# Reordered prologue: first loads on one queue, early x/w3/xg work moved forward, eps set on VectorE

A Trainium2 kernel in raw Bass, reviewed for correctness before it was run.

## The reference

~~~python
import numpy as np
import jax
import jax.numpy as jnp
def _softmax(x, axis=-1):
    return jax.nn.softmax(x, axis=axis)
def _gelu(x):
    return jax.nn.gelu(x, approximate=True)
def _silu(x):
    return jax.nn.silu(x)
def _sigmoid(x):
    return jax.nn.sigmoid(x)
def _layernorm(x, axis=-1, eps=1e-05):
    m = jnp.mean(x, axis=axis, keepdims=True)
    v = jnp.var(x, axis=axis, keepdims=True)
    return (x - m) / jnp.sqrt(v + eps)
def _scatter_add(tgt, idx, src, axis=0):
    return tgt.at[idx].add(src)
def _segment_sum(src, seg, n):
    return jax.ops.segment_sum(src, seg, n)
kernel_name = 'mk_adj_preln_d1_adj_r2_12aef9'
def setup_inputs(seed: int=0):
    np.random.seed(seed)
    _w = jnp.asarray
    def _rec_inputs():
        import jax
        import jax.numpy as jnp
        _gk = jax.random.key(seed)
        x = -0.0002928 + 1 * jax.random.normal(jax.random.fold_in(_gk, 1), (4096, 256), jnp.float32)
        _a = jax.random.bernoulli(jax.random.fold_in(_gk, 2), 0.000488281, (4096, 4096))
        _a = jnp.logical_or(_a, jnp.eye(4096, dtype=bool))
        _af = _a.astype(jnp.float32)
        _af = _af * jax.random.uniform(jax.random.fold_in(_gk, 3), (4096, 4096), jnp.float32, 0.05, 1)
        adj = _af
        return (x, adj)
    x, adj = _rec_inputs()
    def _L0_gnn_setup():
        import jax, jax.numpy as jnp
        import numpy as np
        N = 4096
        IN_F = 256
        NFEAT = 256
        OUT_F = 256
        key = jax.random.key(seed)
        k1, k2, k3, k4, k5 = jax.random.split(key, 5)
        stdv = 1.0 / np.sqrt(OUT_F)
        return {'input': jax.random.normal(k1, (N, IN_F), dtype=jnp.float32), 'adj': jax.random.uniform(k2, (N, N), dtype=jnp.float32), 'x': jax.random.normal(k3, (N, NFEAT), dtype=jnp.float32), 'weight': jax.random.uniform(k4, (IN_F + N + NFEAT, OUT_F), minval=-stdv, maxval=stdv, dtype=jnp.float32), 'bias': jax.random.uniform(k5, (OUT_F,), minval=-stdv, maxval=stdv, dtype=jnp.float32)}
    _L0_gnn_all = _L0_gnn_setup()
    _L0_gnn_in = {k: v for k, v in _L0_gnn_all.items() if k in ('x', 'weight', 'bias')}
    del _L0_gnn_all
    return {'x': x, 'adj': adj, 'L0_gnn_x': _L0_gnn_in['x'], 'L0_gnn_weight': _L0_gnn_in['weight'], 'L0_gnn_bias': _L0_gnn_in['bias']}
def reference(x, adj, L0_gnn_x, L0_gnn_weight, L0_gnn_bias):
    import jax
    import jax.numpy as jnp
    def _L0_gnn_ref(input, adj, x, weight, bias):
        import jax, jax.numpy as jnp
        import numpy as np
        N = 4096
        IN_F = 256
        NFEAT = 256
        OUT_F = 256
        support = jnp.concatenate((adj @ input, adj, x), axis=1)
        return support @ weight + bias
    h = jnp.maximum(_layernorm(x, axis=-1), 0.0)
    x = x + _L0_gnn_ref(h, adj, L0_gnn_x, L0_gnn_weight, L0_gnn_bias)
    return x
_drawn_inputs = setup_inputs
def setup_inputs(seed=0):
    import zlib
    import numpy as np
    out = dict(_drawn_inputs(seed))
    spreads = {}
    factors = {}
    for name, (base, spread) in spreads.items():
        noise = np.random.default_rng([zlib.crc32(name.encode()), seed]).standard_normal(out[name].shape)
        drawn = base * np.exp(spread * noise) if base else spread * noise
        out[name] = jnp.asarray(drawn.astype(out[name].dtype))
    for name, factor in factors.items():
        out[name] = (out[name] * factor).astype(out[name].dtype)
    return out
~~~

## The kernel before

This version passed the check below.

~~~python
import concourse.bass as bass
from concourse import mybir
from contextlib import ExitStack
P = 128
N = 4096
F = 256
FC = F // P
KT = N // P
TPC = 2
CHUNKS = KT // TPC
TPG = 4
ROWS = TPG * P
GROUPS = N // ROWS
RING = 4
ITER = CHUNKS // RING
EPS = 1e-5
assert ITER == TPG
def build(nc, x, adj, xg, w1, w2, w3, bias, out):
    f32 = mybir.dt.float32
    f32r = mybir.dt.float32r
    ALU = mybir.AluOpType
    ACT = mybir.ActivationFunctionType
    ctx = ExitStack()
    with ctx:
        def sb(name, shape, dt=f32):
            return ctx.enter_context(nc.sbuf_tensor(name, shape, dt))
        def sem(name):
            return ctx.enter_context(nc.semaphore(name))
        V = sb("V", [P, KT + FC, 2, F], f32r)
        X = sb("X", [P, KT, F])
        raw = sb("raw", [P, RING, TPC, ROWS])
        aH = sb("aH", [P, RING, TPC, ROWS], f32r)
        aL = sb("aL", [P, RING, TPC, ROWS], f32r)
        xgraw = sb("xgraw", [P, FC, ROWS])
        xgH = sb("xgH", [P, FC, ROWS], f32r)
        xgL = sb("xgL", [P, FC, ROWS], f32r)
        w2s = sb("w2s", [P, RING, TPC, F])
        w1raw = sb("w1raw", [P, FC, F])
        w3raw = sb("w3raw", [P, FC, F])
        w1H = sb("w1H", [P, FC, F], f32r)
        w1L = sb("w1L", [P, FC, F], f32r)
        bias_all = sb("bias_all", [P, F])
        ident = sb("ident", [P, P])
        eps = sb("eps", [P, 1])
        bn = sb("bn", [P, 2, TPC, 6])
        mv = sb("mv", [P, 2, TPC, 2])
        sd = sb("sd", [P, 2, TPC])
        r0 = sb("r0", [P, 2, TPC])
        nwt = sb("nwt", [P, 2, 5, TPC])
        rstd = sb("rstd", [P, 2, TPC])
        nmr = sb("nmr", [P, 2, TPC])
        xn = sb("xn", [P, 2, TPC, F])
        hH = sb("hH", [P, 2, FC, TPC * P], f32r)
        hL = sb("hL", [P, 2, FC, TPC * P], f32r)
        vf = sb("vf", [P, 2, TPC, F])
        outs = sb("outs", [P, TPG, F])
        acc = ctx.enter_context(nc.psum_tensor("acc", [P, 2 * TPG, 2, F], f32))
        hT = [acc[:, 4 + b, :, :] for b in range(2)]
        vP = [acc[:, 6 + b, :, :] for b in range(2)]
        w1_loaded, w3_loaded = sem("w1_loaded"), sem("w3_loaded")
        bias_loaded = sem("bias_loaded")
        x_first = [sem(f"x_first{i}") for i in range(RING)]
        x_loaded = [sem(f"x_loaded{i}") for i in range(RING)]
        w2_loaded = [sem(f"w2_loaded{i}") for i in range(RING)]
        adj_loaded = [sem(f"adj_loaded{i}") for i in range(RING)]
        xg_loaded = sem("xg_loaded")
        ident_zero, ident_ready, eps_ready = sem("ident_zero"), sem("ident_ready"), sem("eps_ready")
        bn_ready, mv_ready = sem("bn_ready"), sem("mv_ready")
        sd_ready, r0_ready = sem("sd_ready"), sem("r0_ready")
        newton, rstd_ready = sem("newton"), sem("rstd_ready")
        xn_ready, hT_ready = sem("xn_ready"), sem("hT_ready")
        hH_ready, h_ready = sem("hH_ready"), sem("h_ready")
        vP_ready, vf_ready = sem("vP_ready"), sem("vf_ready")
        vH_ready, v_ready = sem("vH_ready"), sem("v_ready")
        w1H_ready, w1_ready = sem("w1H_ready"), sem("w1_ready")
        w3H_ready, w3_ready = sem("w3H_ready"), sem("w3_ready")
        xgH_ready, xg_ready, xg_used = sem("xgH_ready"), sem("xg_ready"), sem("xg_used")
        aH_ready, a_ready = sem("aH_ready"), sem("a_ready")
        tile_summed = sem("tile_summed")
        biased, half_added, evacuated = sem("biased"), sem("half_added"), sem("evacuated")
        out_stored, tail_stored = sem("out_stored"), sem("tail_stored")
        block = ctx.enter_context(nc.Block())
        def inside(i, last):
            return not isinstance(i, int) or 0 <= i < last
        def later(i, first):
            return not isinstance(i, int) or i >= first
        def at(i, step):
            return isinstance(i, int) and i == step
        def chunk_load(n, slot):
            return (n + (RING - slot)) * (16 // RING)
        LEAD = 4
        def steps(eng, step):
            for t in range(-LEAD, 0):
                step(t, t % RING)
            with eng.Fori(0, ITER - 1) as i:
                for u in range(RING):
                    step(i * RING + u, u)
            for t in range(CHUNKS - RING, CHUNKS):
                step(t, t % RING)
        def groups(eng, group):
            group(1, 1)
            with eng.Fori(0, (GROUPS - 2) // 2) as pair:
                group(pair * 2 + 2, 0)
                group(pair * 2 + 3, 1)
        @block.sync
        def _(sp):
            def load_adj(g, c, slot):
                sp.dma_start(raw[:, slot], adj[g, c]).then_inc(adj_loaded[slot], 16)
            def load_w2(s, slot):
                sp.dma_start(w2s[:, slot], w2[:, bass.ds(s * TPC, TPC), :]).then_inc(w2_loaded[slot], 16)
            sp.dma_start(X[:, 0:TPC, :], x[:, 0:TPC, :]).then_inc(x_first[0], 16)
            sp.dma_start(xgraw[:], xg[0]).then_inc(xg_loaded, 16)
            for s in range(RING):
                load_w2(s, s)
                load_adj(0, s, s)
            with sp.Fori(1, ITER) as i:
                for u in range(RING):
                    c = i * RING + u
                    sp.wait_ge(vf_ready, c - (RING - 1))
                    load_w2(c, u)
                    sp.wait_ge(a_ready, c - (RING - 1))
                    load_adj(0, c, u)
            with sp.Fori(1, GROUPS) as g:
                sp.wait_ge(xg_ready, g)
                sp.dma_start(xgraw[:], xg[g]).then_inc(xg_loaded, 16)
                with sp.Fori(0, ITER) as i:
                    for u in range(RING):
                        sp.wait_ge(a_ready, g * CHUNKS + i * RING + (u - (RING - 1)))
                        load_adj(g, i * RING + u, u)
            for j in range(TPG):
                sp.wait_ge(evacuated, (GROUPS - 1) * TPG + j + 1)
                sp.dma_start(out[GROUPS - 1, :, j, :], outs[:, j, :]).then_inc(tail_stored, 16)
            sp.wait_ge(tail_stored, 16 * TPG)
        @block.gpsimd
        def _(pool):
            nc.gpsimd.memset(ident[:], 0.0).then_inc(ident_zero, 1)
            nc.gpsimd.memset(eps[:], EPS).then_inc(eps_ready, 1)
            pool.wait_ge(ident_zero, 1)
            nc.gpsimd.affine_select(out=ident[:], in_=ident[:], compare_op=ALU.not_equal, fill=1.0, base=0,
                                    pattern=[[-1, P]], channel_multiplier=1).then_inc(ident_ready, 1)
            def step(t, u):
                s = t + LEAD
                b = u % 2
                if not inside(s, CHUNKS):
                    return
                var, mean = mv[:, b, :, 1], mv[:, b, :, 0]
                half, r15, negmean, sq, cube = (nwt[:, b, k, :] for k in range(5))
                r = r0[:, b]
                pool.wait_ge(r0_ready, s + 1)
                if later(s, 2):
                    pool.wait_ge(xn_ready, s - 1)
                nc.gpsimd.tensor_tensor(sq, r, r, ALU.mult).then_inc(newton, 1)
                nc.gpsimd.tensor_scalar(half, var, EPS, -0.5, ALU.add, ALU.mult).then_inc(newton, 1)
                nc.gpsimd.tensor_scalar(r15, r, 1.5, 1.0, ALU.mult, ALU.mult).then_inc(newton, 1)
                nc.gpsimd.tensor_scalar(negmean, mean, -1.0, 1.0, ALU.mult, ALU.mult).then_inc(newton, 1)
                pool.wait_ge(newton, s * 7 + 4)
                nc.gpsimd.tensor_tensor(sq, sq, half, ALU.mult).then_inc(newton, 1)
                pool.wait_ge(newton, s * 7 + 5)
                nc.gpsimd.tensor_tensor(cube, sq, r, ALU.mult).then_inc(newton, 1)
                pool.wait_ge(newton, s * 7 + 6)
                nc.gpsimd.tensor_tensor(rstd[:, b], cube, r15, ALU.add).then_inc(newton, 1)
                pool.wait_ge(newton, s * 7 + 7)
                nc.gpsimd.tensor_tensor(nmr[:, b], negmean, rstd[:, b], ALU.mult).then_inc(rstd_ready, 1)
                if inside(s + RING, CHUNKS):
                    load_x(s + RING, u)
            def load_x(s, slot):
                pool.dma_start(X[:, bass.ds(s * TPC, TPC), :], x[:, bass.ds(s * TPC, TPC), :])\
                    .then_inc(x_loaded[slot], 16)
            for t in range(-LEAD, 0):
                step(t, t % RING)
            with pool.Fori(0, ITER - 2) as i:
                for u in range(RING):
                    step(i * RING + u, u)
            for t in range(CHUNKS - 2 * RING, CHUNKS - RING):
                step(t, t % RING)
            pool.wait_ge(xn_ready, CHUNKS)
            pool.wait_ge(bias_loaded, 16)
            with pool.Fori(0, GROUPS - 1) as g:
                with pool.Fori(0, TPG) as j:
                    tile = X[:, bass.ds(g * TPG + j, 1), :]
                    nc.gpsimd.tensor_tensor(tile, tile, bias_all[:].rearrange("p (a f) -> p a f", a=1),
                                            ALU.add).then_inc(biased, 1)
                pool.wait_ge(evacuated, g * TPG + TPG)
                pool.dma_start(out[g], outs[:]).then_inc(out_stored, 16)
            for j in range(TPG):
                tile = X[:, (GROUPS - 1) * TPG + j, :]
                nc.gpsimd.tensor_tensor(tile, tile, bias_all[:], ALU.add).then_inc(biased, 1)
            pool.wait_ge(out_stored, 16 * (GROUPS - 1))
        @block.scalar
        def _(act):
            act.dma_start(w1raw[:], w1).then_inc(w1_loaded, 16)
            for s in range(1, RING):
                act.dma_start(X[:, s * TPC:(s + 1) * TPC, :], x[:, s * TPC:(s + 1) * TPC, :])\
                    .then_inc(x_first[s], 16)
            act.dma_start(w3raw[:], w3).then_inc(w3_loaded, 16)
            act.dma_start(bias_all[:], bias.to_broadcast([P, F])).then_inc(bias_loaded, 16)
            def split_high(n, slot):
                act.wait_ge(adj_loaded[slot], chunk_load(n, slot))
                act.wait_ge(tile_summed, n * TPG + TPG)
                nc.scalar.activation(aH[:, slot], raw[:, slot], ACT.Copy).then_inc(aH_ready, 1)
            def split_xg_high(g):
                act.wait_ge(xg_loaded, g * 16 + 16)
                if later(g, 1):
                    act.wait_ge(xg_used, g)
                nc.scalar.activation(xgH[:], xgraw[:], ACT.Copy).then_inc(xgH_ready, 1)
            def step(t, u):
                if at(t, -3):
                    act.wait_ge(w1_loaded, 16)
                    nc.scalar.activation(w1H[:], w1raw[:], ACT.Copy).then_inc(w1H_ready, 1)
                    act.wait_ge(w3_loaded, 16)
                    nc.scalar.activation(V[:, KT:KT + FC, 0, :], w3raw[:], ACT.Copy).then_inc(w3H_ready, 1)
                if inside(t + 2, CHUNKS):
                    s, b = t + 2, u % 2
                    act.wait_ge(hT_ready, s + 1)
                    if later(s, 2):
                        act.wait_ge(vP_ready, s - 1)
                    nc.scalar.activation(hH[:, b], hT[b], ACT.Relu).then_inc(hH_ready, 1)
                if inside(t + 1, CHUNKS):
                    s, b = t + 1, (u + 1) % 2
                    act.wait_ge(vf_ready, s + 1)
                    nc.scalar.activation(V[:, bass.ds(s * TPC, TPC), 0, :], vf[:, b], ACT.Copy)\
                        .then_inc(vH_ready, 1)
                if at(t, -3):
                    split_xg_high(0)
                if inside(t + 3, CHUNKS):
                    split_high(t + 3, (u + 3) % RING)
                if inside(t + 3, CHUNKS):
                    s, b = t + 3, (u + 3) % 2
                    act.wait_ge(rstd_ready, s + 1)
                    if later(s, 2):
                        act.wait_ge(hT_ready, s - 1)
                    for k in range(TPC):
                        last = nc.scalar.activation(xn[:, b, k, :], X[:, bass.ds(s * TPC + k, 1), :], ACT.Identity,
                                                    bias=nmr[:, b, k:k + 1], scale=rstd[:, b, k:k + 1])
                    last.then_inc(xn_ready, 1)
                if inside(t + LEAD, CHUNKS):
                    s, b = t + LEAD, u % 2
                    act.wait_ge(mv_ready, s + 1)
                    if later(s, 2):
                        act.wait_ge(r0_ready, s - 1)
                    nc.scalar.activation(sd[:, b], mv[:, b, :, 1], ACT.Sqrt, bias=eps[:]).then_inc(sd_ready, 1)
            def group(g, par):
                split_xg_high(g)
                with act.Fori(0, ITER) as i:
                    for u in range(RING):
                        split_high(g * CHUNKS + i * RING + u, u)
            act.wait_ge(eps_ready, 1)
            steps(act, step)
            groups(act, group)
        @block.vector
        def _(dve):
            nc.vector.memset(outs[:], 0.0).then_inc(tile_summed, RING * TPG)
            def split_low(n, slot):
                dve.wait_ge(aH_ready, n + 1)
                nc.vector.tensor_tensor(aL[:, slot], raw[:, slot], aH[:, slot].bitcast(f32), ALU.subtract)\
                    .then_inc(a_ready, 1)
            def split_xg_low(g):
                dve.wait_ge(xgH_ready, g + 1)
                nc.vector.tensor_tensor(xgL[:], xgraw[:], xgH[:].bitcast(f32), ALU.subtract).then_inc(xg_ready, 1)
            def evacuate(e, par, j):
                tile = X[:, bass.ds(e * TPG + j, 1), :]
                o = outs[:, bass.ds(j, 1), :]
                if later(e, 1):
                    dve.wait_ge(out_stored, e * 16)
                dve.wait_ge(biased, e * TPG + j + 1)
                dve.wait_ge(tile_summed, e * (CHUNKS * TPG) + ((RING + CHUNKS - 1) * TPG + 1) + j)
                nc.vector.tensor_tensor(o, acc[:, bass.ds(par * TPG + j, 1), 1, :], tile, ALU.add)\
                    .then_inc(half_added, 1)
                dve.wait_ge(half_added, e * TPG + j + 1)
                nc.vector.tensor_tensor(o, acc[:, bass.ds(par * TPG + j, 1), 0, :], o, ALU.add)\
                    .then_inc(evacuated, 1)
            def step(t, u):
                if inside(t + LEAD, CHUNKS):
                    s, b = t + LEAD, u % 2
                    if later(s, 2):
                        dve.wait_ge(rstd_ready, s - 1)
                    if later(s, RING):
                        dve.wait_ge(x_loaded[u], chunk_load(s - RING, u))
                    else:
                        dve.wait_ge(x_first[s], 16)
                    for k in range(TPC):
                        last = nc.vector.bn_stats(bn[:, b, k, :], X[:, bass.ds(s * TPC + k, 1), :])
                    last.then_inc(bn_ready, 1)
                if at(t, -3):
                    dve.wait_ge(w1H_ready, 1)
                    nc.vector.tensor_tensor(w1L[:], w1raw[:], w1H[:].bitcast(f32), ALU.subtract)\
                        .then_inc(w1_ready, 1)
                    dve.wait_ge(w3H_ready, 1)
                    nc.vector.tensor_tensor(V[:, KT:KT + FC, 1, :], w3raw[:], V[:, KT:KT + FC, 0, :].bitcast(f32),
                                            ALU.subtract).then_inc(w3_ready, 1)
                if inside(t + 2, CHUNKS):
                    s, b = t + 2, u % 2
                    dve.wait_ge(hH_ready, s + 1)
                    nc.vector.scalar_tensor_tensor(out=hL[:, b], in0=hT[b], scalar=0.0, in1=hH[:, b].bitcast(f32),
                                                   op0=ALU.max, op1=ALU.subtract).then_inc(h_ready, 1)
                if inside(t + 1, CHUNKS):
                    s, b = t + 1, (u + 1) % 2
                    vt = V[:, bass.ds(s * TPC, TPC), :, :]
                    dve.wait_ge(vH_ready, s + 1)
                    nc.vector.tensor_tensor(vt[:, :, 1, :], vf[:, b], vt[:, :, 0, :].bitcast(f32), ALU.subtract)\
                        .then_inc(v_ready, 1)
                if at(t, -2):
                    split_xg_low(0)
                if inside(t + LEAD, CHUNKS):
                    dve.wait_ge(bn_ready, t + LEAD + 1)
                if inside(t + 2, CHUNKS):
                    split_low(t + 2, (u + 2) % RING)
                if inside(t + LEAD, CHUNKS):
                    s, b = t + LEAD, u % 2
                    for k in range(TPC):
                        last = nc.vector.bn_aggr(mv[:, b, k, :], bn[:, b, k, :])
                    last.then_inc(mv_ready, 1)
                if inside(t + 2, CHUNKS):
                    s, b = t + 2, u % 2
                    slot = (u + 2) % RING
                    dve.wait_ge(w2_loaded[slot], chunk_load(s, slot))
                    dve.wait_ge(vP_ready, s + 1)
                    if later(s, 2):
                        dve.wait_ge(v_ready, s - 1)
                    nc.vector.tensor_tensor(vf[:, b], vP[b], w2s[:, slot], ALU.add).then_inc(vf_ready, 1)
                if inside(t + LEAD, CHUNKS):
                    s, b = t + LEAD, u % 2
                    dve.wait_ge(sd_ready, s + 1)
                    nc.vector.reciprocal(r0[:, b], sd[:, b]).then_inc(r0_ready, 1)
            def group(g, par):
                split_xg_low(g)
                with dve.Fori(0, ITER) as i:
                    for u in range(RING):
                        split_low(g * CHUNKS + i * RING + u, u)
                    evacuate(g - 1, 1 - par, i)
            steps(dve, step)
            groups(dve, group)
            for j in range(TPG):
                evacuate(GROUPS - 1, 1, j)
        @block.tensor
        def _(pe):
            def products(bank, high, low, v, first, last):
                nc.tensor.matmul(acc[:, bank], high, v, start=first, stop=False)
                return nc.tensor.matmul(acc[:, bank, 0, :], low, v[:, 0, :], start=False, stop=last)
            def sum_xg(g, par):
                pe.wait_ge(xg_ready, g + 1)
                for j in range(TPG):
                    rows = slice(j * P, (j + 1) * P)
                    for f in range(FC):
                        last = products(par * TPG + j, xgH[:, f, rows], xgL[:, f, rows], V[:, KT + f], f == 0, False)
                last.then_inc(xg_used, 1)
            def sum_tiles(c, slot, par, tiles):
                for j in tiles:
                    rows = slice(j * P, (j + 1) * P)
                    for k in range(TPC):
                        v = V[:, bass.ds(c * TPC + k, 1), :, :].rearrange("p a h f -> p (a h) f")
                        last = products(par * TPG + j, aH[:, slot, k, rows], aL[:, slot, k, rows], v, False,
                                        at(c, CHUNKS - 1) and k == TPC - 1)
                    last.then_inc(tile_summed, 1)
            def step(t, u):
                if inside(t + 2, CHUNKS):
                    s, b = t + 2, u % 2
                    pe.wait_ge(xn_ready, s + 1)
                    if at(s, 0):
                        pe.wait_ge(ident_ready, 1)
                    if later(s, 2):
                        pe.wait_ge(h_ready, s - 1)
                    for f in range(FC):
                        for k in range(TPC):
                            last = nc.tensor.transpose(hT[b][:, f, k * P:(k + 1) * P],
                                                       xn[:, b, k, f * P:(f + 1) * P], ident[:])
                    last.then_inc(hT_ready, 1)
                if at(t, -1):
                    pe.wait_ge(w3_ready, 1)
                    sum_xg(0, 0)
                if inside(t, CHUNKS):
                    pe.wait_ge(v_ready, t + 1)
                    pe.wait_ge(a_ready, t + 1)
                    sum_tiles(t, u, 0, range(0, TPG - 1))
                if inside(t + 2, CHUNKS):
                    s, b = t + 2, u % 2
                    pe.wait_ge(h_ready, s + 1)
                    if at(s, 0):
                        pe.wait_ge(w1_ready, 1)
                    if later(s, 2):
                        pe.wait_ge(vf_ready, s - 1)
                    for k in range(TPC):
                        nodes = slice(k * P, (k + 1) * P)
                        for f in range(FC):
                            h_high, h_low = hH[:, b, f, nodes], hL[:, b, f, nodes]
                            nc.tensor.matmul(vP[b][:, k], h_high, w1H[:, f, :], start=f == 0, stop=False)
                            nc.tensor.matmul(vP[b][:, k], h_high, w1L[:, f, :], start=False, stop=False)
                            last = nc.tensor.matmul(vP[b][:, k], h_low, w1H[:, f, :], start=False,
                                                    stop=f == FC - 1)
                    last.then_inc(vP_ready, 1)
                if inside(t, CHUNKS):
                    sum_tiles(t, u, 0, range(TPG - 1, TPG))
            def sum_chunk(n, c, slot, par):
                pe.wait_ge(a_ready, n + 1)
                sum_tiles(c, slot, par, range(TPG))
            def group(g, par):
                if later(g, 2):
                    pe.wait_ge(evacuated, g * TPG - TPG)
                sum_xg(g, par)
                with pe.Fori(0, ITER - 1) as i:
                    for u in range(RING):
                        sum_chunk(g * CHUNKS + i * RING + u, i * RING + u, u, par)
                for c in range(CHUNKS - RING, CHUNKS):
                    sum_chunk(g * CHUNKS + c, c, c % RING, par)
            steps(pe, step)
            groups(pe, group)
def kernel(x, adj, L0_gnn_x, L0_gnn_weight, L0_gnn_bias):
    import numpy as np
    import concourse.bacc as bacc
    from concourse.bass_utils import run_bass_kernel_spmd
    w = np.asarray(L0_gnn_weight)
    tiles = lambda a: np.ascontiguousarray(np.asarray(a).reshape(-1, P, F).transpose(1, 0, 2))
    arrays = {
        "x": tiles(x),
        "adj": np.ascontiguousarray(
            np.asarray(adj).reshape(GROUPS, ROWS, CHUNKS, TPC, P).transpose(0, 2, 4, 3, 1)),
        "xg": np.ascontiguousarray(np.asarray(L0_gnn_x).reshape(GROUPS, ROWS, FC, P).transpose(0, 3, 2, 1)),
        "w1": tiles(w[:F]),
        "w2": tiles(w[F:F + N]),
        "w3": tiles(w[F + N:]),
        "bias": np.ascontiguousarray(np.asarray(L0_gnn_bias).reshape(1, F)),
    }
    nc = bacc.Bacc("TRN2", target_bir_lowering=False, num_devices=1)
    args = [nc.dram_tensor(name, a.shape, mybir.dt.from_np(a.dtype), kind="ExternalInput").ap()
            for name, a in arrays.items()]
    out = nc.dram_tensor("out", (GROUPS, P, TPG, F), mybir.dt.float32, kind="ExternalOutput").ap()
    build(nc, *args, out)
    r = run_bass_kernel_spmd(nc, [arrays], core_ids=[0])
    return r.results[0]["out"].transpose(0, 2, 1, 3).reshape(N, F)
~~~

## The change

The change shortens the fill of the software pipeline before the main loop. All first loads go on the sync queue in the order in which they are needed. The layer-norm statistics of the first four chunks are produced ahead of the adjacency split of their own prologue step. The `xg @ w3` products move to the first prologue step, so TensorE has work while the normalised activations are prepared. The `eps` constant is now set by VectorE, whose memset also gives `tile_summed` its starting credit, so the `outs` memset and the `eps_ready` semaphore go away.

~~~diff
--- before.py
+++ after.py
@@ -63,9 +63,9 @@
         x_loaded = [sem(f"x_loaded{i}") for i in range(RING)]
         w2_loaded = [sem(f"w2_loaded{i}") for i in range(RING)]
         adj_loaded = [sem(f"adj_loaded{i}") for i in range(RING)]
         xg_loaded = sem("xg_loaded")
-        ident_zero, ident_ready, eps_ready = sem("ident_zero"), sem("ident_ready"), sem("eps_ready")
+        ident_zero, ident_ready = sem("ident_zero"), sem("ident_ready")
         bn_ready, mv_ready = sem("bn_ready"), sem("mv_ready")
         sd_ready, r0_ready = sem("sd_ready"), sem("r0_ready")
         newton, rstd_ready = sem("newton"), sem("rstd_ready")
         xn_ready, hT_ready = sem("xn_ready"), sem("hT_ready")
@@ -83,8 +83,10 @@
         def inside(i, last):
             return not isinstance(i, int) or 0 <= i < last
         def later(i, first):
             return not isinstance(i, int) or i >= first
+        def early(i):
+            return isinstance(i, int) and i < 0
         def at(i, step):
             return isinstance(i, int) and i == step
         def chunk_load(n, slot):
             return (n + (RING - slot)) * (16 // RING)
@@ -107,13 +109,25 @@
             def load_adj(g, c, slot):
                 sp.dma_start(raw[:, slot], adj[g, c]).then_inc(adj_loaded[slot], 16)
             def load_w2(s, slot):
                 sp.dma_start(w2s[:, slot], w2[:, bass.ds(s * TPC, TPC), :]).then_inc(w2_loaded[slot], 16)
-            sp.dma_start(X[:, 0:TPC, :], x[:, 0:TPC, :]).then_inc(x_first[0], 16)
+            def load_first_x(s):
+                sp.dma_start(X[:, s * TPC:(s + 1) * TPC, :], x[:, s * TPC:(s + 1) * TPC, :]).then_inc(x_first[s], 16)
+            load_first_x(0)
+            sp.dma_start(w3raw[:], w3).then_inc(w3_loaded, 16)
             sp.dma_start(xgraw[:], xg[0]).then_inc(xg_loaded, 16)
-            for s in range(RING):
+            load_first_x(1)
+            sp.dma_start(w1raw[:], w1).then_inc(w1_loaded, 16)
+            load_adj(0, 0, 0)
+            load_w2(0, 0)
+            load_first_x(2)
+            load_adj(0, 1, 1)
+            load_w2(1, 1)
+            load_first_x(3)
+            for s in range(2, RING):
+                load_adj(0, s, s)
                 load_w2(s, s)
-                load_adj(0, s, s)
+            sp.dma_start(bias_all[:], bias.to_broadcast([P, F])).then_inc(bias_loaded, 16)
             with sp.Fori(1, ITER) as i:
                 for u in range(RING):
                     c = i * RING + u
                     sp.wait_ge(vf_ready, c - (RING - 1))
@@ -133,9 +147,8 @@
             sp.wait_ge(tail_stored, 16 * TPG)
         @block.gpsimd
         def _(pool):
             nc.gpsimd.memset(ident[:], 0.0).then_inc(ident_zero, 1)
-            nc.gpsimd.memset(eps[:], EPS).then_inc(eps_ready, 1)
             pool.wait_ge(ident_zero, 1)
             nc.gpsimd.affine_select(out=ident[:], in_=ident[:], compare_op=ALU.not_equal, fill=1.0, base=0,
                                     pattern=[[-1, P]], channel_multiplier=1).then_inc(ident_ready, 1)
             def step(t, u):
@@ -187,14 +200,8 @@
                 nc.gpsimd.tensor_tensor(tile, tile, bias_all[:], ALU.add).then_inc(biased, 1)
             pool.wait_ge(out_stored, 16 * (GROUPS - 1))
         @block.scalar
         def _(act):
-            act.dma_start(w1raw[:], w1).then_inc(w1_loaded, 16)
-            for s in range(1, RING):
-                act.dma_start(X[:, s * TPC:(s + 1) * TPC, :], x[:, s * TPC:(s + 1) * TPC, :])\
-                    .then_inc(x_first[s], 16)
-            act.dma_start(w3raw[:], w3).then_inc(w3_loaded, 16)
-            act.dma_start(bias_all[:], bias.to_broadcast([P, F])).then_inc(bias_loaded, 16)
             def split_high(n, slot):
                 act.wait_ge(adj_loaded[slot], chunk_load(n, slot))
                 act.wait_ge(tile_summed, n * TPG + TPG)
                 nc.scalar.activation(aH[:, slot], raw[:, slot], ACT.Copy).then_inc(aH_ready, 1)
@@ -203,13 +210,16 @@
                 if later(g, 1):
                     act.wait_ge(xg_used, g)
                 nc.scalar.activation(xgH[:], xgraw[:], ACT.Copy).then_inc(xgH_ready, 1)
             def step(t, u):
-                if at(t, -3):
+                if at(t, -LEAD):
+                    act.wait_ge(w3_loaded, 16)
+                    nc.scalar.activation(V[:, KT:KT + FC, 0, :], w3raw[:], ACT.Copy).then_inc(w3H_ready, 1)
+                    deviation(t + LEAD, u % 2)
+                    split_xg_high(0)
+                if at(t, -LEAD + 1):
                     act.wait_ge(w1_loaded, 16)
                     nc.scalar.activation(w1H[:], w1raw[:], ACT.Copy).then_inc(w1H_ready, 1)
-                    act.wait_ge(w3_loaded, 16)
-                    nc.scalar.activation(V[:, KT:KT + FC, 0, :], w3raw[:], ACT.Copy).then_inc(w3H_ready, 1)
                 if inside(t + 2, CHUNKS):
                     s, b = t + 2, u % 2
                     act.wait_ge(hT_ready, s + 1)
                     if later(s, 2):
@@ -219,38 +229,42 @@
                     s, b = t + 1, (u + 1) % 2
                     act.wait_ge(vf_ready, s + 1)
                     nc.scalar.activation(V[:, bass.ds(s * TPC, TPC), 0, :], vf[:, b], ACT.Copy)\
                         .then_inc(vH_ready, 1)
-                if at(t, -3):
-                    split_xg_high(0)
                 if inside(t + 3, CHUNKS):
-                    split_high(t + 3, (u + 3) % RING)
-                if inside(t + 3, CHUNKS):
-                    s, b = t + 3, (u + 3) % 2
-                    act.wait_ge(rstd_ready, s + 1)
-                    if later(s, 2):
-                        act.wait_ge(hT_ready, s - 1)
-                    for k in range(TPC):
-                        last = nc.scalar.activation(xn[:, b, k, :], X[:, bass.ds(s * TPC + k, 1), :], ACT.Identity,
-                                                    bias=nmr[:, b, k:k + 1], scale=rstd[:, b, k:k + 1])
-                    last.then_inc(xn_ready, 1)
-                if inside(t + LEAD, CHUNKS):
-                    s, b = t + LEAD, u % 2
-                    act.wait_ge(mv_ready, s + 1)
-                    if later(s, 2):
-                        act.wait_ge(r0_ready, s - 1)
-                    nc.scalar.activation(sd[:, b], mv[:, b, :, 1], ACT.Sqrt, bias=eps[:]).then_inc(sd_ready, 1)
+                    if early(t):
+                        normalise(t + 3, (u + 3) % 2)
+                        deviation(t + LEAD, u % 2)
+                        split_high(t + 3, (u + 3) % RING)
+                    else:
+                        split_high(t + 3, (u + 3) % RING)
+                        normalise(t + 3, (u + 3) % 2)
+                if inside(t + LEAD, CHUNKS) and not early(t):
+                    deviation(t + LEAD, u % 2)
+            def normalise(s, b):
+                act.wait_ge(rstd_ready, s + 1)
+                if later(s, 2):
+                    act.wait_ge(hT_ready, s - 1)
+                for k in range(TPC):
+                    last = nc.scalar.activation(xn[:, b, k, :], X[:, bass.ds(s * TPC + k, 1), :], ACT.Identity,
+                                                bias=nmr[:, b, k:k + 1], scale=rstd[:, b, k:k + 1])
+                last.then_inc(xn_ready, 1)
+            def deviation(s, b):
+                act.wait_ge(mv_ready, s + 1)
+                if later(s, 2):
+                    act.wait_ge(r0_ready, s - 1)
+                nc.scalar.activation(sd[:, b], mv[:, b, :, 1], ACT.Sqrt, bias=eps[:]).then_inc(sd_ready, 1)
             def group(g, par):
                 split_xg_high(g)
                 with act.Fori(0, ITER) as i:
                     for u in range(RING):
                         split_high(g * CHUNKS + i * RING + u, u)
-            act.wait_ge(eps_ready, 1)
+            act.wait_ge(tile_summed, RING * TPG)
             steps(act, step)
             groups(act, group)
         @block.vector
         def _(dve):
-            nc.vector.memset(outs[:], 0.0).then_inc(tile_summed, RING * TPG)
+            nc.vector.memset(eps[:], EPS).then_inc(tile_summed, RING * TPG)
             def split_low(n, slot):
                 dve.wait_ge(aH_ready, n + 1)
                 nc.vector.tensor_tensor(aL[:, slot], raw[:, slot], aH[:, slot].bitcast(f32), ALU.subtract)\
                     .then_inc(a_ready, 1)
@@ -280,15 +294,21 @@
                         dve.wait_ge(x_first[s], 16)
                     for k in range(TPC):
                         last = nc.vector.bn_stats(bn[:, b, k, :], X[:, bass.ds(s * TPC + k, 1), :])
                     last.then_inc(bn_ready, 1)
-                if at(t, -3):
+                    if early(t):
+                        dve.wait_ge(bn_ready, s + 1)
+                        aggregate(s, b)
+                if at(t, -LEAD):
+                    dve.wait_ge(w3H_ready, 1)
+                    nc.vector.tensor_tensor(V[:, KT:KT + FC, 1, :], w3raw[:], V[:, KT:KT + FC, 0, :].bitcast(f32),
+                                            ALU.subtract).then_inc(w3_ready, 1)
+                    invert(t + LEAD, u % 2)
+                    split_xg_low(0)
+                if at(t, -LEAD + 1):
                     dve.wait_ge(w1H_ready, 1)
                     nc.vector.tensor_tensor(w1L[:], w1raw[:], w1H[:].bitcast(f32), ALU.subtract)\
                         .then_inc(w1_ready, 1)
-                    dve.wait_ge(w3H_ready, 1)
-                    nc.vector.tensor_tensor(V[:, KT:KT + FC, 1, :], w3raw[:], V[:, KT:KT + FC, 0, :].bitcast(f32),
-                                            ALU.subtract).then_inc(w3_ready, 1)
                 if inside(t + 2, CHUNKS):
                     s, b = t + 2, u % 2
                     dve.wait_ge(hH_ready, s + 1)
                     nc.vector.scalar_tensor_tensor(out=hL[:, b], in0=hT[b], scalar=0.0, in1=hH[:, b].bitcast(f32),
@@ -298,31 +318,31 @@
                     vt = V[:, bass.ds(s * TPC, TPC), :, :]
                     dve.wait_ge(vH_ready, s + 1)
                     nc.vector.tensor_tensor(vt[:, :, 1, :], vf[:, b], vt[:, :, 0, :].bitcast(f32), ALU.subtract)\
                         .then_inc(v_ready, 1)
-                if at(t, -2):
-                    split_xg_low(0)
-                if inside(t + LEAD, CHUNKS):
+                if inside(t + LEAD, CHUNKS) and not early(t):
                     dve.wait_ge(bn_ready, t + LEAD + 1)
                 if inside(t + 2, CHUNKS):
                     split_low(t + 2, (u + 2) % RING)
-                if inside(t + LEAD, CHUNKS):
-                    s, b = t + LEAD, u % 2
-                    for k in range(TPC):
-                        last = nc.vector.bn_aggr(mv[:, b, k, :], bn[:, b, k, :])
-                    last.then_inc(mv_ready, 1)
+                if inside(t + LEAD, CHUNKS) and not early(t):
+                    aggregate(t + LEAD, u % 2)
                 if inside(t + 2, CHUNKS):
                     s, b = t + 2, u % 2
                     slot = (u + 2) % RING
                     dve.wait_ge(w2_loaded[slot], chunk_load(s, slot))
                     dve.wait_ge(vP_ready, s + 1)
                     if later(s, 2):
                         dve.wait_ge(v_ready, s - 1)
                     nc.vector.tensor_tensor(vf[:, b], vP[b], w2s[:, slot], ALU.add).then_inc(vf_ready, 1)
-                if inside(t + LEAD, CHUNKS):
-                    s, b = t + LEAD, u % 2
-                    dve.wait_ge(sd_ready, s + 1)
-                    nc.vector.reciprocal(r0[:, b], sd[:, b]).then_inc(r0_ready, 1)
+                if inside(t + LEAD, CHUNKS) and not at(t, -LEAD):
+                    invert(t + LEAD, u % 2)
+            def aggregate(s, b):
+                for k in range(TPC):
+                    last = nc.vector.bn_aggr(mv[:, b, k, :], bn[:, b, k, :])
+                last.then_inc(mv_ready, 1)
+            def invert(s, b):
+                dve.wait_ge(sd_ready, s + 1)
+                nc.vector.reciprocal(r0[:, b], sd[:, b]).then_inc(r0_ready, 1)
             def group(g, par):
                 split_xg_low(g)
                 with dve.Fori(0, ITER) as i:
                     for u in range(RING):
@@ -352,8 +372,11 @@
                         last = products(par * TPG + j, aH[:, slot, k, rows], aL[:, slot, k, rows], v, False,
                                         at(c, CHUNKS - 1) and k == TPC - 1)
                     last.then_inc(tile_summed, 1)
             def step(t, u):
+                if at(t, -LEAD):
+                    pe.wait_ge(w3_ready, 1)
+                    sum_xg(0, 0)
                 if inside(t + 2, CHUNKS):
                     s, b = t + 2, u % 2
                     pe.wait_ge(xn_ready, s + 1)
                     if at(s, 0):
@@ -364,11 +387,8 @@
                         for k in range(TPC):
                             last = nc.tensor.transpose(hT[b][:, f, k * P:(k + 1) * P],
                                                        xn[:, b, k, f * P:(f + 1) * P], ident[:])
                     last.then_inc(hT_ready, 1)
-                if at(t, -1):
-                    pe.wait_ge(w3_ready, 1)
-                    sum_xg(0, 0)
                 if inside(t, CHUNKS):
                     pe.wait_ge(v_ready, t + 1)
                     pe.wait_ge(a_ready, t + 1)
                     sum_tiles(t, u, 0, range(0, TPG - 1))
~~~

## The check

The check is the build for the chip, then a run in the instruction-level simulator with its race detector on. The run must end, and the outputs must be finite and agree with the reference within bounds. The ways it can end:

A. it passes
B. a data race: two accesses to the same memory (SBUF, PSUM or DRAM) that nothing orders, a PSUM bank conflict among them
C. a semaphore race: a wait that different increments can meet, or an increment or clear that is not ordered with a wait and can change what the wait sees
D. deadlock or hang: instructions wait on each other for ever, whether the build finds the cycle, the simulator stops, or the run times out
E. NaN or inf turns up in an output or on the way
F. wrong values: finite, but they differ from the reference by more than the check allows
G. a read of memory that was never written or still holds another tile's data, or an access out of bounds
H. the build refuses the kernel: no space, an operand or instruction that the hardware rules do not allow, or a check of the builder such as low-precision accumulation
I. the chip stops the program with an error

## The review, before the run

**Prologue order (highest risk).** Four engines were reordered for t = -4..-1, so a cyclic wait is the main danger.

- t=-4: VectorE runs `bn_stats` and `aggregate(0)` (`mv_ready`=1) before it waits on `w3H_ready`. ScalarE makes w3H first, then `deviation(0)` on `mv_ready`>=1, then xgH. VectorE follows with w3L, `invert(0)` on `sd_ready`>=1, and xgL. Both engines use the same order. PE needs only `w3_ready` and `xg_ready`>=1.
- t=-3: VectorE posts `mv_ready`=2 before waiting on `w1H_ready`. ScalarE does w1H, then `normalise(0)` (`rstd_ready`>=1, fed by r0(0)), `deviation(1)`, `split_high(0)`. `invert(1)` needs `sd_ready`>=2, which is available.
- t=-2: `bn_stats(2)` needs `rstd_ready`>=1. ScalarE needs `hT_ready`>=1, and PE gets `xn_ready`=1 from t=-3. `deviation(2)` needs `mv_ready`>=3 and `r0_ready`>=1, both posted earlier. `split_low(0)` needs `aH_ready`>=1 from t=-3. `vf(0)` needs `vP_ready`>=1, which rests on `h_ready` and `w1_ready`. `invert(2)` needs `sd_ready`>=3, posted before `split_high(1)`.
- t=-1: `normalise(2)` needs `rstd_ready`>=3. Pool has r0(2) and `xn_ready`>=1. `deviation(3)` needs `mv_ready`>=4, which VectorE posts at the head of its step.
- t=0: `split_low(2)` needs `aH_ready`>=3, posted at the end of ScalarE t=-1. From here the steady order is unchanged. No cycle found.

**Counts.** `deviation` runs at t=-4 explicitly, at t=-3..-1 in the `early` branch, and at t=0..11 under `not early(t)`, which is 16. `aggregate` runs 4 + 12 times. `invert` runs 1 + 15 times. `split_xg_high(0)`, `split_xg_low(0)` and `sum_xg(0, 0)` each still run once. In the Fori loops t is not an int, so `early` is False as intended.

**`tile_summed` as the eps signal.** `nc.vector.memset(eps[:], EPS).then_inc(tile_summed, RING * TPG)` gives 16, and ScalarE opens with `act.wait_ge(tile_summed, RING * TPG)`. PE could add to this semaphore only after `a_ready`>=1, hence after `split_high(0)`, hence after this wait. Only the memset can meet the wait. Later thresholds `n * TPG + TPG` and the evacuation offset keep the same credit of 16.

**Dropped `outs` memset.** The first add in `evacuate` writes all of `o` before the second reads it. Each store waits for the tiles it stores through `evacuated`. There is no uninitialised read.

**Double buffers with early aggregation.** `aggregate(2)` overwrites `mv[:, 0]`. Its readers are the ScalarE sqrt of chunk 0 and two Pool ops, all behind `dve.wait_ge(rstd_ready, s - 1)`. The same wait covers `r0[:, 0]` and, transitively, `bn[:, 0]`. The same-engine read after `bn_stats` has `dve.wait_ge(bn_ready, s + 1)`. `sd` is guarded by `r0_ready`, and `xn` by `hT_ready`.

**PSUM.** The early `sum_xg(0, 0)` writes banks 0-3 with `start` at f == 0. Transposes use banks 4-5 and vP uses 6-7. The PSUM page says a start clears bits only in its own bank, so the open groups survive the transposes. No other engine reads banks 0-3 until evacuation.

**w3/xg data for PE.** `w3_ready` follows `w3H_ready`, and `xg_ready` follows `xgH_ready`, so both halves are ordered before the matmuls. `xg_used` still reaches 1 before group 1 rewrites xgH.

**Loads.** Every first load has its own semaphore, or a ring slot's first 16. The sync queue issues all of them before its first wait, so nothing can block there. Consumers of X, w1raw, w3raw and xgraw wait directly or through ScalarE's or VectorE's signal. `bias_loaded` is still waited on by Pool. The DMA page says issue order on a queue does not order completion, and no code here relies on it.

**Names and numerics.** `normalise`, `deviation`, `aggregate` and `invert` are defined after `step` but before `steps(...)` calls it. No `eps_ready` use remains. The arithmetic is unchanged apart from where it is scheduled.

Least trusted place: the ScalarE/VectorE interleaving at t=-2 and t=-1, where each waits on the other several times per step. It traced cleanly.

Chances: A 93%, B 2%, C 1.5%, D 1.5%, E 0.3%, F 0.5%, G 0.5%, H 0.5%, I 0.2%.

Forecast: A

## The result

The version passed the check.

## Which parts matter

Each of these was run through the same check:

- the change without its part at lines 252 to 284 (from `nc.vector.memset(outs[:], 0.0).then_inc(tile_summed, RING * TPG)`) of the kernel before: deadlocked ("DeadlockException: Deadlock detected! / simulate(): machine quiescent with 21 timeline(s) still parked — deadlock: /   core 0 I-1523: parked on SemWait { wait: SyncWait { sync_type: semaphore, id: 139, ant_name: Some("w3_ready"), wait_mode: sem_ge_imm, wait_value: Some(1), wait_reg: None }, receive_overhead_ns: 12 }")

## Why

The version passed, and one run with a part left out shows one tie that the prologue needs.

**The handshake at the first step.** PE now opens step t = -4 with `pe.wait_ge(w3_ready, 1)` and then `sum_xg(0, 0)`, which waits for `xg_ready` >= 1. Both come from VectorE's t = -4. There, in code order, VectorE does `bn_stats`, `aggregate(s, b)`, the w3 low half (`w3_ready`), `invert(t + LEAD, u % 2)` and `split_xg_low(0)`. ScalarE's t = -4 does the w3 high half, `deviation(t + LEAD, u % 2)`, then `split_xg_high(0)`. None of these waits needs PE, and each signal that one of the two engines awaits from the other is posted ahead of any wait that would close a cycle, so PE's opening wait is met.

**What the left-out run decides.** Without the part at lines 252 to 284, VectorE loses the early `aggregate`, the moved w3 low half, the first `invert` and the moved `split_xg_low(0)`. It also loses the `eps` memset; the old `outs` memset stays in its place and gives the same credit of 16. The removal of their old places is still applied, so nothing posts `w3_ready`. The tool reported a timeline parked on `w3_ready` >= 1, the wait that PE now meets first.

By the code, no early aggregation runs either, because the later call sits under `not early(t)`. ScalarE would then stop in `deviation` for chunk 0, on `mv_ready` >= 1. VectorE, at t = -3, would stop on `w1H_ready`, which ScalarE posts only after that. The printed message counts 21 parked timelines but shows one. This run is a case of missing producers; it does not test each line of the part alone.

**Slips that would close a cycle (not run).**
- Suppose `split_xg_low(0)` had stayed at t = -2 on VectorE, after the `hL` operation for chunk 0, while PE's `sum_xg(0, 0)` moved to t = -4. VectorE waits for `hH_ready` ahead of the xg split. ScalarE posts `hH_ready` after `hT_ready`. PE posts `hT_ready` after `sum_xg`, which waits for the xg split.
- Suppose the first `invert` had moved forward and `aggregate` had stayed at its old place later in the step. VectorE would wait for `sd_ready`, which ScalarE posts only after `mv_ready`, which VectorE would post further down its own stream.

**Buffers aggregated early.** `mv[:, 0]` is rewritten for chunk 2. Ahead of it stands `dve.wait_ge(rstd_ready, s - 1)`, that is `rstd_ready` >= 1. Pool posts that after its reads of `var` and `mean` for chunk 0 are waited for through `newton`, and Pool began behind `r0_ready`, hence behind the sqrt. `dve.wait_ge(bn_ready, s + 1)` orders the aggregation after the `bn_stats` writes on the same engine.

**The credit on `tile_summed`.** The eps memset adds `RING * TPG` = 16 in one increment, and ScalarE opens with a wait for 16. PE adds to this semaphore only after `a_ready` >= 1, which rests on `split_high(0)`, which follows that wait. Without the wait, the first sqrt would be tied to the eps memset only through VectorE's instruction order and `mv_ready`; if PE could add sooner, its increments could count toward the wait.

**`outs` without a memset.** In `evacuate` the first add writes all of `o`; the second waits for `half_added` before reading it. Stores wait for `evacuated`.

**PSUM.** One `[2, F]` fp32 slice of `acc` is 2 KiB, one bank. `sum_xg(0, 0)` opens banks 0 to 3; transposes use 4 and 5, and `vP` uses 6 and 7. The Trainium skill's page "PSUM — Partial Sum Buffer" says a first matmul clears the written-bits of its own bank only, so the transposes and `vP` products that now follow `sum_xg(0, 0)` leave its open sums intact.

**Not settled.** Nothing shown measures whether the prologue became shorter. The eps change, the load order and the ScalarE reorder were not left out one by one.

## On a chip

The pass says nothing about time on a chip, and nothing shown covers how a chip rounds the f32r high halves. The Trainium skill's page "ScalarE: Activation LUTs" gives `Sqrt` a loose error budget; the code follows it with a Newton step on Pool, but its accuracy on a chip was not run.

## The review in hindsight

The forecast was right. The deciding step was the trace of t = -4 to -1, with the line "Both engines use the same order", backed by counts that give 16 deviations, 16 aggregations and 16 inversions. The left-out run bears on the same place: once VectorE's moved block is missing, PE's first wait has no producer.

One step is thin. The review says "PE needs only `w3_ready` and `xg_ready`>=1" and goes on. It does not say that PE is now blocked at the head of its stream, so that ScalarE and VectorE must reach `split_xg_low(0)` without any signal from PE. The move depends on that property. The t = -4 orders it lists do imply it, so the verdict did not suffer.

## What to carry to other kernels

When a wait is moved to the head of an engine's stream, find its producer in the other streams and check that nothing ahead of the producer depends, directly or through another engine, on the engine now blocked. When work moves between steps of a hand-synchronised pipeline, count each operation once over prologue, loop and tail: guards such as `not early(t)` remove a producer as surely as a deletion does. The left-out run shows the result of a missing producer, a semaphore that stays at zero and a deadlock.
